# Feed-forward tail: where the base bias is added, how the PSUM output banks are opened, and which engine computes the final layer norm for each token tile

A Trainium2 kernel in raw Bass, reviewed for correctness before it was run.

## The reference

~~~python
import numpy as np
import jax
import jax.numpy as jnp
def _softmax(x, axis=-1):
    return jax.nn.softmax(x, axis=axis)
def _gelu(x):
    return jax.nn.gelu(x, approximate=True)
def _silu(x):
    return jax.nn.silu(x)
def _sigmoid(x):
    return jax.nn.sigmoid(x)
def _layernorm(x, axis=-1, eps=1e-05):
    m = jnp.mean(x, axis=axis, keepdims=True)
    v = jnp.var(x, axis=axis, keepdims=True)
    return (x - m) / jnp.sqrt(v + eps)
def _scatter_add(tgt, idx, src, axis=0):
    return tgt.at[idx].add(src)
def _segment_sum(src, seg, n):
    return jax.ops.segment_sum(src, seg, n)
kernel_name = 'mk_seq_postln_d1_jaxref_r8_3d4cdb'
def setup_inputs(seed: int=0):
    np.random.seed(seed)
    _w = jnp.asarray
    def _L0_attn_setup():
        import jax, jax.numpy as jnp
        import numpy as np
        BATCH, SEQ, HIDDEN = (2, 512, 512)
        HEADS, HEAD_DIM, BLOCK = (32, 128, 32)
        LAYER_IDX, N_LAYERS = (1, 32)
        EPS = 1e-05
        def _decays():
            base = 1.0 / 2.0 ** (8.0 / HEADS)
            exponent = jnp.arange(HEADS, dtype=jnp.float32) + 1.0
            factor = 1.0 - LAYER_IDX / (N_LAYERS - 1 + 1e-05) + 1e-05
            slope = (base ** exponent * factor)[:, None, None]
            r = jnp.arange(BLOCK, dtype=jnp.float32) + 1.0
            q_decay = jnp.exp(-slope * r[:, None])
            k_decay = jnp.exp(-slope * (BLOCK - r)[:, None])
            diff = r[:, None] - r[None, :]
            diag = slope[None] * diff[None, None]
            diag = jnp.where(diag >= 0, -diag, -jnp.inf)
            diag_decay = jnp.exp(diag)
            block_decay = jnp.exp(-slope * BLOCK)
            return (q_decay, k_decay, diag_decay, block_decay)
        key = jax.random.key(seed)
        ks = jax.random.split(key, 5)
        s = 0.02
        return {'hidden_states': jax.random.normal(ks[0], (BATCH, SEQ, HIDDEN), jnp.float32), 'qkv_w': jax.random.normal(ks[1], (3 * HEADS * HEAD_DIM, HIDDEN), jnp.float32) * s, 'out_w': jax.random.normal(ks[2], (HIDDEN, HEADS * HEAD_DIM), jnp.float32) * s, 'gate_w': jax.random.normal(ks[3], (HEADS * HEAD_DIM, HIDDEN), jnp.float32) * s, 'norm_w': jnp.ones((HEADS * HEAD_DIM,), jnp.float32)}
    _L0_attn_in = _L0_attn_setup()
    def _L0_ffn_setup():
        import jax, jax.numpy as jnp
        import numpy as np
        SCALING = 32.0 / 16.0
        key = jax.random.key(seed)
        ks = jax.random.split(key, 7)
        B, T, D, O, R, E = (4, 256, 512, 512, 16, 8)
        x = jax.random.normal(ks[0], (B, T, D), dtype=jnp.float32)
        base_W = jax.random.normal(ks[1], (O, D), dtype=jnp.float32) * D ** (-0.5)
        base_b = jax.random.normal(ks[2], (O,), dtype=jnp.float32) * 0.01
        router_W = jax.random.normal(ks[3], (2 * E - 1, D), dtype=jnp.float32) * D ** (-0.5)
        router_b = jax.random.normal(ks[4], (2 * E - 1,), dtype=jnp.float32) * 0.01
        A = jax.random.normal(ks[5], (E, R, D), dtype=jnp.float32) * D ** (-0.5)
        Bm = jax.random.normal(ks[6], (E, O, R), dtype=jnp.float32) * R ** (-0.5)
        assigned_idx = 0
        others = [i for i in range(E) if i != assigned_idx]
        expert_map = jnp.array([assigned_idx] * E + others, dtype=jnp.int32)
        return {'x': x, 'base_W': base_W, 'base_b': base_b, 'router_W': router_W, 'router_b': router_b, 'A': A, 'B': Bm, 'expert_map': expert_map}
    _L0_ffn_in = _L0_ffn_setup()
    _d = {'L0_attn_hidden_states': _L0_attn_in['hidden_states'], 'L0_attn_qkv_w': _L0_attn_in['qkv_w'], 'L0_attn_out_w': _L0_attn_in['out_w'], 'L0_attn_gate_w': _L0_attn_in['gate_w'], 'L0_attn_norm_w': _L0_attn_in['norm_w'], 'L0_ffn_base_W': _L0_ffn_in['base_W'], 'L0_ffn_base_b': _L0_ffn_in['base_b'], 'L0_ffn_router_W': _L0_ffn_in['router_W'], 'L0_ffn_router_b': _L0_ffn_in['router_b'], 'L0_ffn_A': _L0_ffn_in['A'], 'L0_ffn_B': _L0_ffn_in['B'], 'L0_ffn_expert_map': _L0_ffn_in['expert_map']}
    _x0 = _d['L0_attn_hidden_states']
    _d['L0_attn_hidden_states'] = jax.random.normal(jax.random.fold_in(jax.random.key(seed), 1), (4, 256, 512), dtype=_x0.dtype)
    del _x0
    return _d
def reference(L0_attn_hidden_states, L0_attn_qkv_w, L0_attn_out_w, L0_attn_gate_w, L0_attn_norm_w, L0_ffn_base_W, L0_ffn_base_b, L0_ffn_router_W, L0_ffn_router_b, L0_ffn_A, L0_ffn_B, L0_ffn_expert_map):
    def _L0_attn_ref(hidden_states, qkv_w, out_w, gate_w, norm_w):
        import jax, jax.numpy as jnp
        import numpy as np
        BATCH, SEQ, HIDDEN = (2, 512, 512)
        HEADS, HEAD_DIM, BLOCK = (32, 128, 32)
        LAYER_IDX, N_LAYERS = (1, 32)
        EPS = 1e-05
        def _decays():
            base = 1.0 / 2.0 ** (8.0 / HEADS)
            exponent = jnp.arange(HEADS, dtype=jnp.float32) + 1.0
            factor = 1.0 - LAYER_IDX / (N_LAYERS - 1 + 1e-05) + 1e-05
            slope = (base ** exponent * factor)[:, None, None]
            r = jnp.arange(BLOCK, dtype=jnp.float32) + 1.0
            q_decay = jnp.exp(-slope * r[:, None])
            k_decay = jnp.exp(-slope * (BLOCK - r)[:, None])
            diff = r[:, None] - r[None, :]
            diag = slope[None] * diff[None, None]
            diag = jnp.where(diag >= 0, -diag, -jnp.inf)
            diag_decay = jnp.exp(diag)
            block_decay = jnp.exp(-slope * BLOCK)
            return (q_decay, k_decay, diag_decay, block_decay)
        b, s, _ = hidden_states.shape
        h, d, bs = (HEADS, HEAD_DIM, BLOCK)
        nb = s // bs
        q_decay, k_decay, diag_decay, block_decay = _decays()
        qkv = jax.nn.silu(hidden_states @ qkv_w.T)
        qkv = qkv.reshape(b, s, h, 3, d)
        q = jnp.moveaxis(qkv[:, :, :, 0], 2, 1)
        k = jnp.moveaxis(qkv[:, :, :, 1], 2, 1)
        v = jnp.moveaxis(qkv[:, :, :, 2], 2, 1)
        def to_blocks(x):
            return jnp.moveaxis(x.reshape(b, h, nb, bs, d), 2, 0)
        qb, kb, vb = (to_blocks(q), to_blocks(k), to_blocks(v))
        def step(kv, blk):
            cq, ck, cv = blk
            scores = jnp.einsum('bhnd,bhmd->bhnm', cq, ck) * diag_decay
            intra = jnp.einsum('bhnm,bhmd->bhnd', scores, cv)
            inter = jnp.einsum('bhnd,bhde->bhne', cq * q_decay, kv)
            kv_next = kv * block_decay + jnp.einsum('bhnd,bhne->bhde', ck * k_decay, cv)
            return (kv_next, intra + inter)
        kv0 = jnp.zeros((b, h, d, d), hidden_states.dtype)
        _, out_blocks = jax.lax.scan(step, kv0, (qb, kb, vb))
        attn = jnp.moveaxis(out_blocks, 0, 2)
        attn = attn.reshape(b, h, s, d).transpose(0, 2, 1, 3).reshape(b, s, h * d)
        xf = attn.astype(jnp.float32)
        xf = xf * jax.lax.rsqrt(jnp.mean(xf * xf, axis=-1, keepdims=True) + EPS)
        normed = norm_w * xf.astype(attn.dtype)
        gate = jax.nn.sigmoid(hidden_states @ gate_w.T)
        return gate * normed @ out_w.T
    def _L0_ffn_ref(x, base_W, base_b, router_W, router_b, A, B, expert_map):
        import jax, jax.numpy as jnp
        import numpy as np
        SCALING = 32.0 / 16.0
        E = A.shape[0]
        base_out = jnp.einsum('btd,od->bto', x, base_W) + base_b
        logits = jnp.einsum('btd,nd->btn', x, router_W) + router_b
        probs = jax.nn.softmax(logits, axis=-1)
        topk_p, topk_i = jax.lax.top_k(probs, E)
        mapped = expert_map[topk_i]
        onehot = (mapped[..., None] == jnp.arange(E)).astype(x.dtype)
        w = jnp.einsum('btk,btke->bte', topk_p, onehot)
        h = jnp.einsum('btd,erd->bter', x, A)
        lora = jnp.einsum('bter,eor->bto', h * w[..., None], B) * SCALING
        return base_out + lora
    x = L0_attn_hidden_states
    x = _layernorm(x + _L0_attn_ref(x, L0_attn_qkv_w, L0_attn_out_w, L0_attn_gate_w, L0_attn_norm_w), axis=-1)
    x = _layernorm(x + _L0_ffn_ref(x, L0_ffn_base_W, L0_ffn_base_b, L0_ffn_router_W, L0_ffn_router_b, L0_ffn_A, L0_ffn_B, L0_ffn_expert_map), axis=-1)
    return x
_drawn_inputs = setup_inputs
def setup_inputs(seed=0):
    import zlib
    import numpy as np
    out = dict(_drawn_inputs(seed))
    spreads = {'L0_attn_norm_w': (1.0, 0.2)}
    factors = {'L0_ffn_base_b': 8.0, 'L0_ffn_router_b': 7.134}
    for name, (base, spread) in spreads.items():
        noise = np.random.default_rng([zlib.crc32(name.encode()), seed]).standard_normal(out[name].shape)
        drawn = base * np.exp(spread * noise) if base else spread * noise
        out[name] = jnp.asarray(drawn.astype(out[name].dtype))
    for name, factor in factors.items():
        out[name] = (out[name] * factor).astype(out[name].dtype)
    return out
~~~

## The kernel before

This version passed the check below.

Parts that the change does not touch are left out, as marked.

~~~python
import numpy as np
import concourse.bass as bass
from concourse import mybir
from concourse.alu_op_type import AluOpType as ALU
from contextlib import ExitStack
FP32 = mybir.dt.float32
FP32R = mybir.dt.float32r
I32 = mybir.dt.int32
ACT = mybir.ActivationFunctionType
AX = mybir.AxisListType
P = 128
BATCH, SEQ, HID = 4, 256, 512
TOK = BATCH * SEQ
TT = TOK // P
HEADS, BLOCK = 32, 32
KT = HID // P
HG = 4
GROUPS = HEADS // HG
W = 512
U = 256
SC = SEQ + P
NEXP, NROUTE, RANK = 8, 15, 16
AR = NEXP * RANK + 16
AW = 256
XB = AW - AR
SCALING = 2.0
EPS = 1e-5
QK0, V0, V1, G01, QK1, G23, QK2, QK3 = range(8)
NB = 8
UNIT = {1: 0, 5: 1, 6: 2, 2: 3, 7: 4, 3: 5, 4: 6}
RING = 16
SLOT = {"first_a": 0, "first_b": 4, "qk0": 0, "va": 7, "vb": 14, "oa": 5, "ob": 9, "g01": 13, "qk1": 4, "g23": 11, "qk2": 2, "qk3": 9}
LOADS0 = ["first", "first_a", "first_b", "g01", "qk1", "g23", "qk2", "qk3"]
LOADS = ["qk0", "va", "vb", "oa", "ob", "g01", "qk1", "g23", "qk2", "qk3"]
LAST_GROUP = {"g01": "qk1", "qk1": "qk2", "g23": "qk3", "qk2": "g01", "qk3": "g23"}
STAGED = [0, 3, 5, 7]
TAIL_LOAD = len(LOADS0) + (GROUPS - 1) * len(LOADS)
NLOADS = TAIL_LOAD + 5
TAIL_O, TAIL_BASE = 0, 8
CONSTS = 7
WARMUP = 6
DVE_X = 3
TAIL_BANK = [4, 5, 6, 7, 0, 1, 2, 3]
FFN_BANK = [0, 1, 2, 3, 7, 6, 0, 1]
HT_BANK = [6, 4]
def load_no(g, name):
    if g == 0:
        return LOADS0.index(name)
    return len(LOADS0) + (g - 1) * len(LOADS) + LOADS.index(name)
def block_no(g, place):
    return NB * g + place - G01
def place_of(n):
    return (n + G01) % NB
def group_of(n):
    return (n + G01) // NB
# ... lines 56 to 59 left out
def build(nc, stream, xt, x, decay, norm_w, base_b, lora_router, router_b, expert_map, ident_in, ones_in, fresh_in, out):
    ctx = ExitStack()
    with ctx:
        def sb(name, shape, dt=FP32):
            return ctx.enter_context(nc.sbuf_tensor(name, shape, dt))
        def sem(name):
            return ctx.enter_context(nc.semaphore(name))
# ... lines 67 to 95 left out
        rb = sb("rb", [P, NROUTE])
        emap = sb("emap", [P, NROUTE], I32)
        fresh = sb("fresh", [P, HG * NROUTE])
        route = sb("route", [P, NEXP, NROUTE])
        rms = sb("rms", [P, TT])
        meansq = sb("meansq", [P, TT])
        warm = sb("warm", [P, TT])
        half_power = sb("half_power", [P, TT])
        total = sb("total", [P, 2 * TT])
        stat = sb("stat", [P, 6])
        mv = sb("mv", [P, 2])
        centre = sb("centre", [P, 2 * TT])
        neg_mean = sb("neg_mean", [P, 2 * TT])
        var = sb("var", [P, 2 * TT])
        rstd = sb("rstd", [P, 2 * TT])
        shift = sb("shift", [P, 2 * TT])
        prob = sb("prob", [P, HG, NROUTE])
        red = sb("red", [P, HG])
        top = sb("top", [P, HG, NEXP])
        above = sb("above", [P, HG, NROUTE])
# ... lines 116 to 134 left out
        ps = ctx.enter_context(nc.psum_tensor("ps", [P, 8, W], FP32))
# ... lines 136 to 161 left out
        mean_done, mean2_done = sem("mean_done"), sem("mean2_done")
        route_set = sem("route_set")
        columns_added = sem("columns_added")
        last_stats, last_rstd, last_ready = sem("last_stats"), sem("last_rstd"), sem("last_ready")
        gate_done, yt_hi, yt_lo = sem("gate_done"), sem("yt_hi"), sem("yt_lo")
        ar_hi, ar_lo, b_hi, b_lo = sem("ar_hi"), sem("ar_lo"), sem("b_hi"), sem("b_lo")
        t_out = sem("t_out")
        ss_done, meansq_done, rms_done, power_set = sem("ss_done"), sem("meansq_done"), sem("rms_done"), sem("power_set")
        acc_scaled, last_added, x1_done, var_done = sem("acc_scaled"), sem("last_added"), sem("x1_done"), sem("var_done")
        affine_done, ln1_done, bias_added = sem("affine_done"), sem("ln1_done"), sem("bias_added")
        pool_step = sem("pool_step")
        tr_done, tr_hi, tr_lo = sem("tr_done"), sem("tr_hi"), sem("tr_lo")
        hl_done, shifted, exp_done, hw_done = sem("hl_done"), sem("shifted"), sem("exp_done"), sem("hw_done")
        ht_done, ht_hi, ht_lo = sem("ht_done"), sem("ht_hi"), sem("ht_lo")
        ffn_done, ffn_read, out_ready = sem("ffn_done"), sem("ffn_read"), sem("out_ready")
        dve_step = sem("dve_step")
        block = ctx.enter_context(nc.Block())
        def half(i):
            return slice(i * W, i * W + W)
        def tile(t):
            return slice(t * P, t * P + P)
        def att_banks(e, c0, c1):
# ... lines 184 to 186 left out
        def f32(ap):
            return ap.bitcast(FP32)
        def hl_bank(f, b):
            return ps[:, 6 - 2 * f + b, :].rearrange("p (t n) -> p t n", t=2)
        def v_part(b, tokens, pair):
# ... lines 192 to 243 left out
        def _(sp):
            def block_load(m):
                s = m % 2
                if m >= 2:
                    sp.wait_ge(t_lo, 2 * (m - 2) + 2)
                sp.dma_start(stage[:, s, 0, :], stream[m, :, 0, :]).then_inc(t_in[s], 16)
                sp.dma_start(stage[:, s, 3:8:2, :], stream[m, :, 1:4, :]).then_inc(t_in[s], 16)
            def rows_load(m, n=2):
                s = m % 2
                if m >= 2:
                    sp.wait_ge(t_lo, 2 * (m - 2) + 2)
                sp.dma_start(stage[:, s, 0:n, :], stream[m, :, 0:n, :]).then_inc(t_in[s], 16)
                sp.dma_start(stage[:, s, n:2 * n, :], stream[m, :, n:2 * n, :]).then_inc(t_in[s], 16)
            def load_decay(h):
                if h >= HEADS:
                    return
                if h >= 2:
                    sp.wait_ge(s_full, 2 * (h - 2) + 2)
                sp.dma_start(dec[:, h % 2, :], decay[h]).then_inc(dec_in[h % 2], 16)
            def next_group(g, name):
                if g + 1 < GROUPS:
# ... lines 265 to 267 left out
            def x_load(i):
                sp.dma_start(quad[:, i // 2, half(i % 2)], xt[i // 2, :, half(i % 2)]).then_inc(x_in[i], 16)
            sp.dma_start(stage[:, 0, 0:2, :], stream[0, :, 0:2, :]).then_inc(w_in[0], 16)
            x_load(0)
            x_load(1)
            sp.dma_start(stage[:, 0, 2:4, :], stream[0, :, 2:4, :]).then_inc(w_in[1], 16)
            for i in range(2, 8):
                x_load(i)
# ... lines 276 to 278 left out
            for dst, src in ((nw[:, :], norm_w), (ident[:, :], ident_in), (ones[:, :], ones_in),
                             (rb[:, :], router_b.partition_broadcast(P)),
                             (emap[:, :], expert_map.partition_broadcast(P)),
                             (fresh[:, :], fresh_in.partition_broadcast(P))):
                sp.dma_start(dst, src).then_inc(const_in, 16)
            rows_load(2)
            for g in range(GROUPS):
# ... lines 286 to 298 left out
                next_group(g, "va")
                next_group(g, "vb")
                load_decay(h + 4)
            sp.wait_ge(v_lo, HEADS)
            for t in range(TT):
                sp.dma_start(res[:, t, :], x[tile(t), :]).then_inc(res_in[t], 16)
            rows_load(TAIL_LOAD + 3)
            sp.wait_ge(s_lo, 2 * HEADS)
            sp.dma_start(ar, lora_router).then_inc(ar_in, 16)
            rows_load(TAIL_LOAD + 4, 1)
            sp.wait_ge(sq_added, 2 * HEADS)
            sp.dma_start(bb, base_b.partition_broadcast(P)).then_inc(bias_in, 16)
            for t in range(TT):
                if t < TT - 1:
                    sp.wait_ge(out_ready, t + 1)
                else:
                    sp.wait_ge(last_ready, 1)
                sp.dma_start(out[tile(t), :], acc[:, t, :]).then_inc(stored[t], 16)
            for t in range(TT):
                sp.wait_ge(stored[t], 16)
        @block.scalar
        def _(act):
            def copy(dst, src, **kw):
                return nc.scalar.activation(dst, src, ACT.Copy, **kw)
            def sums_hi(g, name, part):
                m = load_no(g, name)
# ... lines 325 to 328 left out
                for i, (slot, before, n) in enumerate(runs):
                    ins = copy(wh[:, slot:slot + n, :], stage[:, m % 2, u0 + before:u0 + before + n, :])
                    if i == len(runs) - 1:
                        ins.then_inc(t_hi, 1)
            def rows_hi(m, slot, e, head=None):
                act.wait_ge(t_in[m % 2], 32 * ((m + 1) // 2))
                kw = {} if head is None else {"scale": nw[:, head:head + 1]}
# ... lines 336 to 426 left out
            def values_hi(h):
# ... lines 428 to 435 left out
                act.wait_ge(att_done, 2 * h)
                copy(vh[:, :, :], v[:, :, tile(h % HG)]).then_inc(v_hi, 1)
            def scores_hi(h, e):
                act.wait_ge(s_full, 2 * h + e + 1)
# ... lines 440 to 449 left out
            def y_split(g, t):
                act.wait_ge(y_done, 2 * HG * g - (2 if t < 4 else 0) + (1 if t < 4 else 0))
                if t >= 2:
                    act.wait_ge(o_done, TT * (g - 1) + t - 1)
                copy(yh[:, t % 2, :, :], y[:, :, tile(t)]).then_inc(y_hi, 1)
            def next_hi(g, name, part_):
                if g + 1 < GROUPS:
# ... lines 457 to 482 left out
            def x_split(i, place):
                act.wait_ge(x_sum, place + 1)
                copy(xh[:, i - 1, :], y[:, place, :]).then_inc(x_hi, 1)
            def first_weights(e):
                act.wait_ge(w_in[e], 16)
# ... lines 488 to 820 left out
            def lora_weights_hi():
                act.wait_ge(t_in[(TAIL_LOAD + 4) % 2], 32 * ((TAIL_LOAD + 5) // 2))
                act.wait_ge(att_done, 2 * HEADS)
                copy(bch_h, stage[:, (TAIL_LOAD + 4) % 2, 0:2, :].rearrange("p a n -> p (a n)")).then_inc(t_hi, 2)
            def variance(n):
                if n < TT:
                    act.wait_ge(mean_done, n + 1)
# ... lines 828 to 830 left out
                nc.scalar.activation(junk[:, n % TT, :], acc[:, n % TT, :], ACT.Square, scale=HID ** -0.5, bias=centre[:, n:n + 1],
                                     accum_out=var[:, n:n + 1]).then_inc(var_done, 1)
            def normalize(n, done):
                act.wait_ge(affine_done, n + 1)
                nc.scalar.activation(acc[:, n % TT, :], acc[:, n % TT, :], ACT.Identity, scale=rstd[:, n:n + 1],
                                     bias=shift[:, n:n + 1]).then_inc(done, 1)
            def transposed(t):
                act.wait_ge(tr_done, t + 1)
                nc.scalar.activation(xh[:, 0:KT, tile(t)], ps[:, 4 + t % 2, :].rearrange("p (k n) -> p k n", k=KT),
                                     ACT.Copy).then_inc(tr_hi, 1)
            def exponent(f):
                act.wait_ge(shifted, f + 1)
                nc.scalar.activation(prob[:, :, :], prob[:, :, :], ACT.Exp).then_inc(exp_done, 1)
            def lora_transposed(f):
                act.wait_ge(ht_done, f + 1)
                nc.scalar.activation(qh[:, half(f)], ps[:, HT_BANK[f], :], ACT.Copy).then_inc(ht_hi, 1)
            tail_rows_hi(6)
            act.wait_ge(yt_lo, 8)
            variance(0)
            variance(1)
            normalize(0, ln1_done)
# ... lines 852 to 857 left out
            act.wait_ge(ar_in, 16)
            nc.scalar.activation(arh, ar, ACT.Copy).then_inc(ar_hi, 1)
            variance(4)
            normalize(3, ln1_done)
            transposed(1)
            normalize(4, ln1_done)
            transposed(2)
            variance(5)
            normalize(5, ln1_done)
            transposed(3)
            transposed(4)
            variance(6)
            normalize(6, ln1_done)
            variance(7)
            transposed(5)
            normalize(7, ln1_done)
            exponent(0)
            transposed(6)
            transposed(7)
            lora_weights_hi()
            lora_transposed(0)
            exponent(1)
            lora_transposed(1)
            for t in range(4):
                variance(TT + t)
            for t in range(4):
                normalize(TT + t, out_ready)
            for t in range(4, 7):
                variance(TT + t)
            for t in range(4, 7):
                normalize(TT + t, out_ready)
            for i in range(2):
                act.wait_ge(dec_in[i], 16 * (HEADS // 2))
        @block.vector
        def _(dve):
            def minus(dst, full, hi):
                return nc.vector.tensor_tensor(dst, full, f32(hi), ALU.subtract)
            def sums_lo(g, name, part):
                m = load_no(g, name)
                dve.wait_ge(t_hi, 2 * m + (1 if part == "A" else 2))
                u0, u1 = (0, 3) if part == "A" else (3, 7)
                runs = pieces(name, u0, u1)
                for i, (slot, before, n) in enumerate(runs):
                    ins = minus(wl[:, slot:slot + n, :], stage[:, m % 2, u0 + before:u0 + before + n, :],
                                wh[:, slot:slot + n, :])
                    if i == len(runs) - 1:
                        ins.then_inc(t_lo, 1)
            def rows_lo(m, slot, e, head=None):
                dve.wait_ge(t_hi, 2 * m + e + 1)
                full, hi, lo = stage[:, m % 2, 2 * e:2 * e + 2, :], wh[:, slot:slot + 2, :], wl[:, slot:slot + 2, :]
# ... lines 908 to 917 left out
            def c22_add(n):
# ... lines 919 to 922 left out
                if n == block_no(GROUPS - 1, QK3):
                    dve.wait_ge(gate_done, 2)
                nc.vector.tensor_tensor(c22_pre, ps[:, B2, :], p5s, ALU.add).then_inc(c22_added, 1)
            def c12_add(n):
                dve.wait_ge(p_done[3], n + 1)
# ... lines 928 to 930 left out
                if n == block_no(GROUPS - 1, QK3):
                    dve.wait_ge(gate_done, 3)
                nc.vector.tensor_tensor(c12_pre, ps[:, B1, :], p5s, ALU.add).then_inc(c12_added, 1)
            def q0_low(n, h):
                dve.wait_ge(q0_hi, h + 1)
# ... lines 936 to 949 left out
            def values_lo(h):
                dve.wait_ge(v_hi, h + 1)
                minus(vl[:, :, :], v[:, :, tile(h % HG)], vh[:, :, :]).then_inc(v_lo, 1)
            def mask(h, e):
                i = 2 * h + e
# ... lines 955 to 974 left out
            def gated(h, e):
# ... lines 976 to 983 left out
                nc.vector.scalar_tensor_tensor(out=dst, in0=dst, scalar=1.0, in1=att_banks(e, 0, SEQ),
                                               op0=ALU.add, op1=ALU.mult).then_inc(y_done, 1)
            def y_low(g, t):
                dve.wait_ge(y_hi, TT * (g - 1) + t + 1)
                minus(yl[:, t % 2, :, :], y[:, :, tile(t)], yh[:, t % 2, :, :]).then_inc(y_lo, 1)
            def out_add(g, t):
                dve.wait_ge(o_done, TT * (g - 1) + t + 1)
# ... lines 991 to 1002 left out
            def tail_rows_lo(i):
                rows_lo(TAIL_LOAD + i // 2, 2 * i, i % 2, HEADS - HG + i if i < 4 else None)
            def x_low(i, dst, hi):
                dve.wait_ge(x_hi, i + 1)
                nc.vector.scalar_tensor_tensor(out=dst, in0=quad[:, i // 2, half(i % 2)], scalar=-1.0, in1=f32(hi),
                                               op0=ALU.mult, op1=ALU.subtract).then_inc(x_lo, 1)
            def x_sums():
                a11, a12, a21, a22 = (quad[:, i, :] for i in range(4))
                nc.vector.tensor_tensor(y[:, 0, :], a21, a22, ALU.subtract).then_inc(x_sum, 1)
                dve.wait_ge(x_sum, 1)
                nc.vector.tensor_tensor(y[:, 1, :], a11, y[:, 0, :], ALU.subtract).then_inc(x_sum, 1)
                nc.vector.tensor_tensor(y[:, 2, :], a21, a11, ALU.subtract).then_inc(x_sum, 1)
                dve.wait_ge(x_sum, 2)
                nc.vector.tensor_tensor(y[:, 3, :], a12, y[:, 1, :], ALU.subtract).then_inc(x_sum, 1)
            def x_sum_low(i, place):
                dve.wait_ge(x_hi, 9 + place)
                minus(xl[:, i - 1, :], y[:, place, :], xh[:, i - 1, :]).then_inc(x_lo, 1)
            def first_weights(e):
                dve.wait_ge(t_hi, e + 1)
                minus(w0l[:, 2 * e:2 * e + 2, :], stage[:, 0, 2 * e:2 * e + 2, :], w0h[:, 2 * e:2 * e + 2, :])\
                    .then_inc(t_lo, 1)
            def first_low(lo, full, hi, hi_done, place, lo_done):
                dve.wait_ge(hi_done, 1)
                dve.wait_ge(d_out, place)
                minus(lo, full, hi).then_inc(lo_done, 1)
            def first_group():
                first_weights(0)
# ... lines 1030 to 1335 left out
            steps = [0]
            def link(ins):
                steps[0] += 1
                ins.then_inc(dve_step, 1)
                dve.wait_ge(dve_step, steps[0])
            def scaled(t):
# ... lines 1342 to 1344 left out
                nc.vector.scalar_tensor_tensor(out=acc[:, t, :], in0=acc[:, t, :], scalar=rms[:, t:t + 1],
                                               in1=res[:, t, :], op0=ALU.mult, op1=ALU.add).then_inc(acc_scaled, 1)
            def first_residual(t):
                if t < DVE_X:
                    dve.wait_ge(last_added, t + 1)
                    dve.wait_ge(res_in[t], 16)
                    nc.vector.scalar_tensor_tensor(out=acc[:, t, :], in0=acc[:, t, :], scalar=rms[:, t:t + 1],
                                                   in1=res[:, t, :], op0=ALU.mult, op1=ALU.add,
                                                   accum_out=total[:, t:t + 1]).then_inc(x1_done, 1)
                else:
                    dve.wait_ge(t_out, t + 1)
                    dve.wait_ge(acc_scaled, t + 1 - DVE_X)
                    nc.vector.scalar_tensor_tensor(out=acc[:, t, :], in0=ps[:, TAIL_BANK[t], :],
                                                   scalar=rms[:, t:t + 1], in1=acc[:, t, :],
                                                   op0=ALU.mult, op1=ALU.add,
                                                   accum_out=total[:, t:t + 1]).then_inc(x1_done, 1)
            def transposed(t):
                dve.wait_ge(tr_hi, t + 1)
                minus(xl[:, 0:KT, tile(t)], ps[:, 4 + t % 2, :].rearrange("p (k n) -> p k n", k=KT),
                      xh[:, 0:KT, tile(t)]).then_inc(tr_lo, 1)
            each = [P, HG, NROUTE]
            def router_logits(f):
# ... lines 1367 to 1372 left out
                nc.vector.tensor_tensor(prob[:, :, :], prob[:, :, :], red[:, :].unsqueeze(2).broadcast_to(each),
                                        ALU.subtract).then_inc(shifted, 1)
            def router_top(f):
                dve.wait_ge(exp_done, f + 1)
# ... lines 1377 to 1382 left out
            def router_weights(f):
# ... lines 1384 to 1397 left out
                link(nc.vector.tensor_tensor(wexp[:, :, :, :],
                                             prob[:, :, :].unsqueeze(2).broadcast_to([P, HG, NEXP, NROUTE]),
                                             route[:, :, :].unsqueeze(1).broadcast_to([P, HG, NEXP, NROUTE]), ALU.mult))
                link(nc.vector.tensor_reduce(wsum[:, :, :], wexp[:, :, :, :], AX.X, ALU.add))
                for b in range(2):
                    two = slice(2 * b, 2 * b + 2)
                    nc.vector.tensor_tensor(
                        hw[:, two, :].rearrange("p t (e r) -> p t e r", e=NEXP),
                        hl_bank(f, b)[:, :, 0:NEXP * RANK].rearrange("p t (e r) -> p t e r", e=NEXP),
                        wsum[:, two, :].unsqueeze(3).broadcast_to([P, 2, NEXP, RANK]), ALU.mult).then_inc(hw_done, 1)
            def first_columns(f):
                dve.wait_ge(bias_added, HG * f + HG)
                for b in range(2):
                    t = HG * f + 2 * b
                    nc.vector.tensor_tensor(acc[:, t:t + 2, 0:XB], acc[:, t:t + 2, 0:XB], hl_bank(f, b)[:, :, AR:AW],
                                            ALU.add).then_inc(columns_added, 1)
            def lora_transposed(f):
                dve.wait_ge(ht_hi, f + 1)
                minus(ql[:, half(f)], ps[:, HT_BANK[f], :], qh[:, half(f)]).then_inc(ht_lo, 1)
            def second_residual(t):
                dve.wait_ge(ffn_done, t + 1)
                dve.wait_ge(bias_added, t + 1)
                dve.wait_ge(columns_added, t // 2 + 1)
                if t == TT - 1:
                    nc.vector.tensor_tensor(acc[:, t, :], acc[:, t, :], ps[:, FFN_BANK[t], :], ALU.add)\
                        .then_inc(ffn_read, 1)
                    return
                nc.vector.scalar_tensor_tensor(out=acc[:, t, :], in0=ps[:, FFN_BANK[t], :], scalar=1.0, in1=acc[:, t, :],
                                               op0=ALU.mult, op1=ALU.add, accum_out=total[:, TT + t:TT + t + 1])\
                    .then_inc(ffn_read, 1)
            def second_centre(t):
                n = TT + t
                dve.wait_ge(ffn_read, t + 1)
                nc.vector.tensor_scalar(centre[:, n:n + 1], total[:, n:n + 1], -1.0 / HID ** 1.5, None, ALU.mult)\
                    .then_inc(mean2_done, 1)
            def last_addition(t):
                dve.wait_ge(t_out, t + 1)
                dve.wait_ge(o_added, (GROUPS - 1) * TT)
                nc.vector.tensor_tensor(acc[:, t, :], acc[:, t, :], ps[:, TAIL_BANK[t], :], ALU.add)\
                    .then_inc(last_added, 1)
            dve.wait_ge(rms_done, 1)
            last_addition(0)
            first_residual(0)
            last_addition(1)
            first_residual(1)
# ... lines 1443 to 1449 left out
            dve.wait_ge(ar_hi, 1)
            minus(arl, ar, arh).then_inc(ar_lo, 1)
            scaled(5)
            first_residual(5)
# ... lines 1454 to 1459 left out
            scaled(7)
            transposed(3)
            first_residual(7)
            tail_rows_lo(6)
            tail_rows_lo(7)
            transposed(4)
            transposed(5)
            dve.wait_ge(route_set, NEXP)
            router_logits(0)
            transposed(6)
            router_top(0)
            transposed(7)
            router_weights(0)
            first_columns(0)
            dve.wait_ge(t_hi, 2 * NLOADS)
            minus(bch_l, stage[:, (TAIL_LOAD + 4) % 2, 0:2, :].rearrange("p a n -> p (a n)"), bch_h).then_inc(t_lo, 2)
            router_logits(1)
            lora_transposed(0)
            router_top(1)
            router_weights(1)
            first_columns(1)
            second_residual(0)
            second_residual(1)
            second_centre(0)
            second_centre(1)
            lora_transposed(1)
            second_residual(2)
            second_residual(3)
            second_centre(2)
            second_centre(3)
            for t in range(4, TT - 1):
                second_residual(t)
                if t > 4:
                    second_centre(t - 1)
            second_centre(TT - 2)
            second_residual(TT - 1)
            dve.wait_ge(ffn_read, TT)
            link(nc.vector.bn_stats(stat[:, :], acc[:, TT - 1, :]))
            nc.vector.bn_aggr(mv[:, :], stat[:, :]).then_inc(last_stats, 1)
            dve.wait_ge(last_rstd, 1)
            nc.vector.tensor_scalar(acc[:, TT - 1, :], acc[:, TT - 1, :], mv[:, 0:1], rstd[:, 2 * TT - 1:2 * TT],
                                    ALU.subtract, ALU.mult).then_inc(last_ready, 1)
        @block.gpsimd
        def _(pool):
            steps = [0]
            def link(ins):
                steps[0] += 1
                ins.then_inc(pool_step, 1)
                pool.wait_ge(pool_step, steps[0])
            def means(n, m=1):
                tiles = slice(n, n + m)
                if n < TT:
                    pool.wait_ge(x1_done, n + m)
                    nc.gpsimd.tensor_scalar(centre[:, tiles], total[:, tiles], -1.0 / HID ** 1.5, None, ALU.mult)\
                        .then_inc(mean_done, 1)
                else:
                    pool.wait_ge(ffn_read, n - TT + m)
                nc.gpsimd.tensor_scalar(neg_mean[:, tiles], total[:, tiles], -1.0 / HID, None, ALU.mult)
            def affine(n, m=1):
                pool.wait_ge(var_done, n + m)
                tiles = slice(n, n + m)
                link(nc.gpsimd.tensor_scalar(var[:, tiles], var[:, tiles], EPS, None, ALU.add))
                link(nc.gpsimd.tensor_tensor(rstd[:, tiles], var[:, tiles], half_power[:, 0:m], ALU.pow))
                nc.gpsimd.tensor_tensor(shift[:, tiles], neg_mean[:, tiles], rstd[:, tiles], ALU.mult)\
                    .then_inc(affine_done, m)
            def add_bias(t):
                pool.wait_ge(bias_in, 16)
                pool.wait_ge(tr_done, t + 1)
                nc.gpsimd.tensor_tensor(acc[:, t, :], acc[:, t, :], bb, ALU.add).then_inc(bias_added, 1)
            parts = [0]
            def sums(g, name):
                m = load_no(g, name)
                s = m % 2
                pool.wait_ge(t_in[s], 32 * ((m + 1) // 2))
                nc.gpsimd.tensor_tensor(stage[:, s, 1:5:3, :], stage[:, s, 0:6:5, :],
                                        stage[:, s, 7:8, :].broadcast_to([P, 2, U]), ALU.add).then_inc(t_part, 1)
                pool.wait_ge(t_part, parts[0] + 1)
                nc.gpsimd.tensor_tensor(stage[:, s, 2, :], stage[:, s, 1, :], stage[:, s, 5, :], ALU.add)\
                    .then_inc(t_part, 1)
                pool.wait_ge(t_part, parts[0] + 2)
                parts[0] += 2
                nc.gpsimd.tensor_tensor(stage[:, s, 6, :], stage[:, s, 2, :], stage[:, s, 3, :], ALU.add)\
# ... lines 1542 to 1545 left out
            def add_squares(h, e):
                pool.wait_ge(sq_done, 2 * h + e + 1)
                if h == 0:
                    pool.wait_ge(sqacc_zero, 1)
                else:
                    pool.wait_ge(sq_added, 2 * (h - 1) + e + 1)
                nc.gpsimd.tensor_tensor(sqacc[:, e, :], sqacc[:, e, :], sq[:, :], ALU.add).then_inc(sq_added, 1)
            nc.gpsimd.memset(half_power[:, :], -0.5).then_inc(power_set, 1)
            nc.gpsimd.memset(sqacc[:, :, :], 0.0).then_inc(sqacc_zero, 1)
            sums(0, "g01")
            pool.wait_ge(x_lo, 12)
            nc.gpsimd.memset(acc[:, :, :], 0.0).then_inc(acc_zero, 1)
            pool.wait_ge(const_in, 16 * (CONSTS - 1))
            for e in range(NEXP):
                nc.gpsimd.tensor_scalar(route[:, e, :], emap[:, :], float(e), SCALING, ALU.is_equal, ALU.mult)\
                    .then_inc(route_set, 1)
            for g in range(GROUPS):
# ... lines 1563 to 1588 left out
                add_squares(h + 1, 1)
            pool.wait_ge(power_set, 1)
            pool.wait_ge(meansq_done, 1)
            nc.gpsimd.tensor_tensor(rms[:, :], meansq[:, :], half_power[:, :], ALU.pow).then_inc(rms_done, 1)
            means(0)
            for t in range(4):
                means(t + 1)
                affine(t)
            affine(4)
            for t in range(5, TT):
                means(t)
                affine(t)
            for t in range(TT):
                add_bias(t)
            for n, m in ((8, 2), (10, 2), (12, 2), (14, 1)):
                means(n, m)
                affine(n, m)
            pool.wait_ge(last_stats, 1)
            link(nc.gpsimd.tensor_scalar(mv[:, 1:2], mv[:, 1:2], EPS, None, ALU.add))
            nc.gpsimd.tensor_tensor(rstd[:, 2 * TT - 1:2 * TT], mv[:, 1:2], half_power[:, 0:1], ALU.pow)\
                .then_inc(last_rstd, 1)
        @block.tensor
        def _(pe):
            def mm3(dst, wt, mv_, start, stop):
                nc.tensor.matmul(dst, wt[0], mv_[0], start=start, stop=False)
                nc.tensor.matmul(dst, wt[0], mv_[1], start=False, stop=False)
                return nc.tensor.matmul(dst, wt[1], mv_[0], start=False, stop=stop)
            def mm3_onto(dst, wt, mv_, start, stop):
                nc.tensor.matmul(dst, wt[0], mv_[0], start=start, stop=False, skip_group_check=True)
                nc.tensor.matmul(dst, wt[0], mv_[1], start=False, stop=False, skip_group_check=True)
                return nc.tensor.matmul(dst, wt[1], mv_[0], start=False, stop=stop, skip_group_check=True)
# ... lines 1620 to 1635 left out
            NAMES = {QK0: "qk0", G01: "g01", QK1: "qk1", G23: "g23", QK2: "qk2", QK3: "qk3"}
            def product(i, bank, n, start=False, stop=False):
                b = place_of(n)
                if b in (V0, V1):
# ... lines 1640 to 1912 left out
            LAST = block_no(GROUPS - 1, QK3)
            def tail_output(t, heads):
                bank = TAIL_BANK[t]
                if heads[0] == 0:
                    pe.wait_ge(yt_lo, 2 if t < 4 else 4)
                    pe.wait_ge(t_lo, 2 * TAIL_LOAD + 2)
                    if bank >= S_B:
                        pe.wait_ge(y_done, 2 * HEADS - (bank < S_B + 2))
# ... lines 1921 to 1928 left out
                for hh in heads:
                    if hh == 2:
                        pe.wait_ge(yt_lo, 6 if t < 4 else 8)
                        pe.wait_ge(t_lo, 2 * TAIL_LOAD + 4)
                    row = TAIL_O + 2 * hh
                    last = mm3(ps[:, bank, :], (yt[hh][0][:, tile(t)], yt[hh][1][:, tile(t)]),
# ... lines 1935 to 1944 left out
            def transposed(t):
                pe.wait_ge(ln1_done, t + 1)
                if t >= 2:
                    pe.wait_ge(tr_lo, t - 1)
                for k in range(KT):
                    last = nc.tensor.transpose(ps[:, 4 + t % 2, tile(k)], acc[:, t, tile(k)], ident[:, :])
                last.then_inc(tr_done, 1)
            def router_and_lora(f):
                if f:
                    pe.wait_ge(tr_lo, TT)
                else:
                    pe.wait_ge(x1_done, 4)
                pe.wait_ge(ar_lo, 1)
                for q in range(4):
                    t = 4 * f + q
                    pe.wait_ge(tr_lo, t + 1)
                    for k in range(KT):
                        last = mm3(hl_bank(f, q // 2)[:, q % 2, :], (xh[:, k, tile(t)], xl[:, k, tile(t)]),
                                   (arh[:, k, :], arl[:, k, :]), k == 0, k == KT - 1)
                last.then_inc(hl_done, 1)
            def mm3_first(bank, wt, hi, lo):
                nc.tensor.matmul(ps[:, bank, :], wt[0], hi, start=True, stop=False, skip_group_check=True)
                nc.tensor.matmul(ps[:, bank, XB:W], wt[0], lo[:, XB:W], start=False, stop=False, skip_group_check=True)
                nc.tensor.matmul(ps[:, bank, XB:W], wt[1], hi[:, XB:W], start=False, stop=False, skip_group_check=True)
            def base(t):
                pe.wait_ge(tr_lo, t + 1)
                if t == 0:
                    pe.wait_ge(t_lo, 2 * NLOADS - 2)
                if t < 4:
                    pe.wait_ge(x1_done, t + 5)
                elif t == 4:
                    pe.wait_ge(columns_added, 2)
                elif t == 5:
                    pe.wait_ge(ht_lo, 1)
                else:
                    pe.wait_ge(ffn_read, t - 5)
                for k in range(KT):
                    row = TAIL_BASE + 2 * k
                    hi, lo = [w[:, row:row + 2, :].rearrange("p a n -> p (a n)") for w in (wh, wl)]
                    if k == 0:
                        mm3_first(FFN_BANK[t], (xh[:, k, tile(t)], xl[:, k, tile(t)]), hi, lo)
                    else:
                        mm3_onto(ps[:, FFN_BANK[t], XB:W], (xh[:, k, tile(t)], xl[:, k, tile(t)]), (hi[:, XB:W], lo[:, XB:W]),
                                 False, False)
            def lora(t):
                if t == 0:
                    pe.wait_ge(t_lo, 2 * NLOADS)
                mm3_onto(ps[:, FFN_BANK[t], :], (qh[:, tile(t)], ql[:, tile(t)]), (bch_h, bch_l),
                    False, True).then_inc(ffn_done, 1)
            def lora_transposed(f):
                pe.wait_ge(hw_done, 2 * f + 2)
                pe.wait_ge(columns_added, 2 * f + 1)
                for q in range(4):
                    last = nc.tensor.transpose(ps[:, HT_BANK[f], tile(q)], hw[:, q, :], ident[:, :])
# ... lines 1999 to 2044 left out
def kernel(L0_attn_hidden_states, L0_attn_qkv_w, L0_attn_out_w, L0_attn_gate_w, L0_attn_norm_w, L0_ffn_base_W,
# ... lines 2046 to 2113 left out
    args = {n: nc.dram_tensor(n, a.shape, mybir.dt.from_np(a.dtype), kind="ExternalInput").ap()
            for n, a in arrays.items()}
    out = nc.dram_tensor("out", (TOK, HID), FP32, kind="ExternalOutput").ap()
# ... lines 2117 to 2120 left out
~~~

## The change

The base bias of every token tile but tile 5 leaves the GpSimd queue. For seven of the eight token tiles ScalarE copies `bb` into the tile's feed-forward PSUM bank, and the base and LoRA matmuls accumulate onto it without a start flag. Tile 5, whose bank last held transposes, is still opened with a start matmul and gets its bias through `acc`. The final layer norms of tiles 5 and 6 move to `bn_stats` on VectorE, and the ScalarE, VectorE and GpSimd tails are reordered to shorten the last stretch.

~~~diff
--- before.py
+++ after.py
@@ -42,8 +42,10 @@
 DVE_X = 3
 TAIL_BANK = [4, 5, 6, 7, 0, 1, 2, 3]
 FFN_BANK = [0, 1, 2, 3, 7, 6, 0, 1]
 HT_BANK = [6, 4]
+STATS = 5
+OPENED = 5
 def load_no(g, name):
     if g == 0:
         return LOADS0.index(name)
     return len(LOADS0) + (g - 1) * len(LOADS) + LOADS.index(name)
@@ -101,10 +103,10 @@
         meansq = sb("meansq", [P, TT])
         warm = sb("warm", [P, TT])
         half_power = sb("half_power", [P, TT])
         total = sb("total", [P, 2 * TT])
-        stat = sb("stat", [P, 6])
-        mv = sb("mv", [P, 2])
+        stat = sb("stat", [P, TT - STATS, 6])
+        mv = sb("mv", [P, TT - STATS, 2])
         centre = sb("centre", [P, 2 * TT])
         neg_mean = sb("neg_mean", [P, 2 * TT])
         var = sb("var", [P, 2 * TT])
         rstd = sb("rstd", [P, 2 * TT])
@@ -167,9 +169,9 @@
         ar_hi, ar_lo, b_hi, b_lo = sem("ar_hi"), sem("ar_lo"), sem("b_hi"), sem("b_lo")
         t_out = sem("t_out")
         ss_done, meansq_done, rms_done, power_set = sem("ss_done"), sem("meansq_done"), sem("rms_done"), sem("power_set")
         acc_scaled, last_added, x1_done, var_done = sem("acc_scaled"), sem("last_added"), sem("x1_done"), sem("var_done")
-        affine_done, ln1_done, bias_added = sem("affine_done"), sem("ln1_done"), sem("bias_added")
+        affine_done, ln1_done, bias_set, bias_added = sem("affine_done"), sem("ln1_done"), sem("bias_set"), sem("bias_added")
         pool_step = sem("pool_step")
         tr_done, tr_hi, tr_lo = sem("tr_done"), sem("tr_hi"), sem("tr_lo")
         hl_done, shifted, exp_done, hw_done = sem("hl_done"), sem("shifted"), sem("exp_done"), sem("hw_done")
         ht_done, ht_hi, ht_lo = sem("ht_done"), sem("ht_hi"), sem("ht_lo")
@@ -304,16 +306,16 @@
                 sp.dma_start(res[:, t, :], x[tile(t), :]).then_inc(res_in[t], 16)
             rows_load(TAIL_LOAD + 3)
             sp.wait_ge(s_lo, 2 * HEADS)
             sp.dma_start(ar, lora_router).then_inc(ar_in, 16)
-            rows_load(TAIL_LOAD + 4, 1)
             sp.wait_ge(sq_added, 2 * HEADS)
             sp.dma_start(bb, base_b.partition_broadcast(P)).then_inc(bias_in, 16)
+            rows_load(TAIL_LOAD + 4, 1)
             for t in range(TT):
-                if t < TT - 1:
+                if t < STATS:
                     sp.wait_ge(out_ready, t + 1)
                 else:
-                    sp.wait_ge(last_ready, 1)
+                    sp.wait_ge(last_ready, t - STATS + 1)
                 sp.dma_start(out[tile(t), :], acc[:, t, :]).then_inc(stored[t], 16)
             for t in range(TT):
                 sp.wait_ge(stored[t], 16)
         @block.scalar
@@ -837,8 +839,18 @@
             def transposed(t):
                 act.wait_ge(tr_done, t + 1)
                 nc.scalar.activation(xh[:, 0:KT, tile(t)], ps[:, 4 + t % 2, :].rearrange("p (k n) -> p k n", k=KT),
                                      ACT.Copy).then_inc(tr_hi, 1)
+            def bias(t):
+                if t < 4:
+                    act.wait_ge(x1_done, t + 5)
+                elif t == 4:
+                    act.wait_ge(hw_done, 2)
+                    act.wait_ge(columns_added, 2)
+                else:
+                    act.wait_ge(ffn_read, t - 5)
+                act.wait_ge(bias_in, 16)
+                nc.scalar.activation(ps[:, FFN_BANK[t], :], bb, ACT.Copy).then_inc(bias_set, 1)
             def exponent(f):
                 act.wait_ge(shifted, f + 1)
                 nc.scalar.activation(prob[:, :, :], prob[:, :, :], ACT.Exp).then_inc(exp_done, 1)
             def lora_transposed(f):
@@ -866,27 +878,36 @@
             normalize(5, ln1_done)
             transposed(3)
             transposed(4)
             variance(6)
+            bias(0)
+            bias(1)
             normalize(6, ln1_done)
             variance(7)
+            bias(2)
             transposed(5)
             normalize(7, ln1_done)
+            bias(3)
             exponent(0)
             transposed(6)
             transposed(7)
             lora_weights_hi()
+            bias(4)
             lora_transposed(0)
             exponent(1)
+            bias(6)
+            variance(TT)
             lora_transposed(1)
-            for t in range(4):
-                variance(TT + t)
-            for t in range(4):
-                normalize(TT + t, out_ready)
-            for t in range(4, 7):
-                variance(TT + t)
-            for t in range(4, 7):
-                normalize(TT + t, out_ready)
+            bias(7)
+            variance(TT + 1)
+            normalize(TT, out_ready)
+            variance(TT + 2)
+            normalize(TT + 1, out_ready)
+            variance(TT + 3)
+            normalize(TT + 2, out_ready)
+            variance(TT + 4)
+            normalize(TT + 3, out_ready)
+            normalize(TT + 4, out_ready)
             for i in range(2):
                 act.wait_ge(dec_in[i], 16 * (HEADS // 2))
         @block.vector
         def _(dve):
@@ -1405,9 +1426,11 @@
                         hw[:, two, :].rearrange("p t (e r) -> p t e r", e=NEXP),
                         hl_bank(f, b)[:, :, 0:NEXP * RANK].rearrange("p t (e r) -> p t e r", e=NEXP),
                         wsum[:, two, :].unsqueeze(3).broadcast_to([P, 2, NEXP, RANK]), ALU.mult).then_inc(hw_done, 1)
             def first_columns(f):
-                dve.wait_ge(bias_added, HG * f + HG)
+                dve.wait_ge(tr_done, HG * f + HG)
+                if f == OPENED // HG:
+                    dve.wait_ge(bias_added, 1)
                 for b in range(2):
                     t = HG * f + 2 * b
                     nc.vector.tensor_tensor(acc[:, t:t + 2, 0:XB], acc[:, t:t + 2, 0:XB], hl_bank(f, b)[:, :, AR:AW],
                                             ALU.add).then_inc(columns_added, 1)
@@ -1415,11 +1438,10 @@
                 dve.wait_ge(ht_hi, f + 1)
                 minus(ql[:, half(f)], ps[:, HT_BANK[f], :], qh[:, half(f)]).then_inc(ht_lo, 1)
             def second_residual(t):
                 dve.wait_ge(ffn_done, t + 1)
-                dve.wait_ge(bias_added, t + 1)
                 dve.wait_ge(columns_added, t // 2 + 1)
-                if t == TT - 1:
+                if t >= STATS:
                     nc.vector.tensor_tensor(acc[:, t, :], acc[:, t, :], ps[:, FFN_BANK[t], :], ALU.add)\
                         .then_inc(ffn_read, 1)
                     return
                 nc.vector.scalar_tensor_tensor(out=acc[:, t, :], in0=ps[:, FFN_BANK[t], :], scalar=1.0, in1=acc[:, t, :],
@@ -1429,8 +1451,16 @@
                 n = TT + t
                 dve.wait_ge(ffn_read, t + 1)
                 nc.vector.tensor_scalar(centre[:, n:n + 1], total[:, n:n + 1], -1.0 / HID ** 1.5, None, ALU.mult)\
                     .then_inc(mean2_done, 1)
+            def statistics(t):
+                dve.wait_ge(ffn_read, t + 1)
+                link(nc.vector.bn_stats(stat[:, t - STATS, :], acc[:, t, :]))
+                nc.vector.bn_aggr(mv[:, t - STATS, :], stat[:, t - STATS, :]).then_inc(last_stats, 1)
+            def second_norm(t):
+                dve.wait_ge(last_rstd, 1 if t < TT - 1 else 2)
+                nc.vector.tensor_scalar(acc[:, t, :], acc[:, t, :], mv[:, t - STATS, 0:1], rstd[:, TT + t:TT + t + 1],
+                                        ALU.subtract, ALU.mult).then_inc(last_ready, 1)
             def last_addition(t):
                 dve.wait_ge(t_out, t + 1)
                 dve.wait_ge(o_added, (GROUPS - 1) * TT)
                 nc.vector.tensor_tensor(acc[:, t, :], acc[:, t, :], ps[:, TAIL_BANK[t], :], ALU.add)\
@@ -1465,41 +1495,37 @@
             transposed(4)
             transposed(5)
             dve.wait_ge(route_set, NEXP)
             router_logits(0)
+            first_columns(0)
             transposed(6)
             router_top(0)
             transposed(7)
             router_weights(0)
-            first_columns(0)
             dve.wait_ge(t_hi, 2 * NLOADS)
             minus(bch_l, stage[:, (TAIL_LOAD + 4) % 2, 0:2, :].rearrange("p a n -> p (a n)"), bch_h).then_inc(t_lo, 2)
             router_logits(1)
+            first_columns(1)
             lora_transposed(0)
             router_top(1)
             router_weights(1)
-            first_columns(1)
-            second_residual(0)
-            second_residual(1)
-            second_centre(0)
-            second_centre(1)
+            for t in range(4):
+                second_residual(t)
+                if t:
+                    second_centre(t - 1)
+            second_centre(3)
             lora_transposed(1)
-            second_residual(2)
-            second_residual(3)
-            second_centre(2)
-            second_centre(3)
-            for t in range(4, TT - 1):
-                second_residual(t)
-                if t > 4:
-                    second_centre(t - 1)
-            second_centre(TT - 2)
-            second_residual(TT - 1)
-            dve.wait_ge(ffn_read, TT)
-            link(nc.vector.bn_stats(stat[:, :], acc[:, TT - 1, :]))
-            nc.vector.bn_aggr(mv[:, :], stat[:, :]).then_inc(last_stats, 1)
-            dve.wait_ge(last_rstd, 1)
-            nc.vector.tensor_scalar(acc[:, TT - 1, :], acc[:, TT - 1, :], mv[:, 0:1], rstd[:, 2 * TT - 1:2 * TT],
-                                    ALU.subtract, ALU.mult).then_inc(last_ready, 1)
+            second_residual(4)
+            second_residual(5)
+            second_centre(4)
+            statistics(5)
+            second_residual(6)
+            statistics(6)
+            second_residual(7)
+            statistics(7)
+            second_norm(5)
+            second_norm(6)
+            second_norm(7)
         @block.gpsimd
         def _(pool):
             steps = [0]
             def link(ins):
@@ -1521,12 +1547,8 @@
                 link(nc.gpsimd.tensor_scalar(var[:, tiles], var[:, tiles], EPS, None, ALU.add))
                 link(nc.gpsimd.tensor_tensor(rstd[:, tiles], var[:, tiles], half_power[:, 0:m], ALU.pow))
                 nc.gpsimd.tensor_tensor(shift[:, tiles], neg_mean[:, tiles], rstd[:, tiles], ALU.mult)\
                     .then_inc(affine_done, m)
-            def add_bias(t):
-                pool.wait_ge(bias_in, 16)
-                pool.wait_ge(tr_done, t + 1)
-                nc.gpsimd.tensor_tensor(acc[:, t, :], acc[:, t, :], bb, ALU.add).then_inc(bias_added, 1)
             parts = [0]
             def sums(g, name):
                 m = load_no(g, name)
                 s = m % 2
@@ -1597,17 +1619,25 @@
             affine(4)
             for t in range(5, TT):
                 means(t)
                 affine(t)
-            for t in range(TT):
-                add_bias(t)
-            for n, m in ((8, 2), (10, 2), (12, 2), (14, 1)):
-                means(n, m)
-                affine(n, m)
-            pool.wait_ge(last_stats, 1)
-            link(nc.gpsimd.tensor_scalar(mv[:, 1:2], mv[:, 1:2], EPS, None, ALU.add))
-            nc.gpsimd.tensor_tensor(rstd[:, 2 * TT - 1:2 * TT], mv[:, 1:2], half_power[:, 0:1], ALU.pow)\
-                .then_inc(last_rstd, 1)
+            def root(t, n):
+                i = t - STATS
+                pool.wait_ge(last_stats, i + n)
+                link(nc.gpsimd.tensor_scalar(mv[:, i:i + n, 1], mv[:, i:i + n, 1], EPS, None, ALU.add))
+                nc.gpsimd.tensor_tensor(rstd[:, TT + t:TT + t + n], mv[:, i:i + n, 1], half_power[:, 0:n], ALU.pow)\
+                    .then_inc(last_rstd, 1)
+            pool.wait_ge(bias_in, 16)
+            pool.wait_ge(tr_done, OPENED + 1)
+            pool.wait_ge(hw_done, 2)
+            nc.gpsimd.tensor_tensor(acc[:, OPENED, :], acc[:, OPENED, :], bb, ALU.add).then_inc(bias_added, 1)
+            for t in range(4):
+                means(TT + t)
+                affine(TT + t)
+            means(TT + 4)
+            affine(TT + 4)
+            root(5, 2)
+            root(7, 1)
         @block.tensor
         def _(pe):
             def mm3(dst, wt, mv_, start, stop):
                 nc.tensor.matmul(dst, wt[0], mv_[0], start=start, stop=False)
@@ -1958,10 +1988,10 @@
                 for q in range(4):
                     t = 4 * f + q
                     pe.wait_ge(tr_lo, t + 1)
                     for k in range(KT):
-                        last = mm3(hl_bank(f, q // 2)[:, q % 2, :], (xh[:, k, tile(t)], xl[:, k, tile(t)]),
-                                   (arh[:, k, :], arl[:, k, :]), k == 0, k == KT - 1)
+                        last = mm3_onto(hl_bank(f, q // 2)[:, q % 2, :], (xh[:, k, tile(t)], xl[:, k, tile(t)]),
+                                        (arh[:, k, :], arl[:, k, :]), k == 0 and q % 2 == 0, k == KT - 1)
                 last.then_inc(hl_done, 1)
             def mm3_first(bank, wt, hi, lo):
                 nc.tensor.matmul(ps[:, bank, :], wt[0], hi, start=True, stop=False, skip_group_check=True)
                 nc.tensor.matmul(ps[:, bank, XB:W], wt[0], lo[:, XB:W], start=False, stop=False, skip_group_check=True)
@@ -1969,24 +1999,20 @@
             def base(t):
                 pe.wait_ge(tr_lo, t + 1)
                 if t == 0:
                     pe.wait_ge(t_lo, 2 * NLOADS - 2)
-                if t < 4:
-                    pe.wait_ge(x1_done, t + 5)
-                elif t == 4:
-                    pe.wait_ge(columns_added, 2)
-                elif t == 5:
+                if t == OPENED:
                     pe.wait_ge(ht_lo, 1)
                 else:
-                    pe.wait_ge(ffn_read, t - 5)
+                    pe.wait_ge(bias_set, t + 1 if t < OPENED else t)
                 for k in range(KT):
                     row = TAIL_BASE + 2 * k
                     hi, lo = [w[:, row:row + 2, :].rearrange("p a n -> p (a n)") for w in (wh, wl)]
-                    if k == 0:
+                    if t == OPENED and k == 0:
                         mm3_first(FFN_BANK[t], (xh[:, k, tile(t)], xl[:, k, tile(t)]), hi, lo)
-                    else:
-                        mm3_onto(ps[:, FFN_BANK[t], XB:W], (xh[:, k, tile(t)], xl[:, k, tile(t)]), (hi[:, XB:W], lo[:, XB:W]),
-                                 False, False)
+                        continue
+                    mm3_onto(ps[:, FFN_BANK[t], XB:W], (xh[:, k, tile(t)], xl[:, k, tile(t)]), (hi[:, XB:W], lo[:, XB:W]),
+                             False, False)
             def lora(t):
                 if t == 0:
                     pe.wait_ge(t_lo, 2 * NLOADS)
                 mm3_onto(ps[:, FFN_BANK[t], :], (qh[:, tile(t)], ql[:, tile(t)]), (bch_h, bch_l),
~~~

## The check

The check is the build for the chip, then a run in the instruction-level simulator with its race detector on. The run must end, and the outputs must be finite and agree with the reference within bounds. The ways it can end:

A. it passes
B. a data race: two accesses to the same memory (SBUF, PSUM or DRAM) that nothing orders, a PSUM bank conflict among them
C. a semaphore race: a wait that different increments can meet, or an increment or clear that is not ordered with a wait and can change what the wait sees
D. deadlock or hang: instructions wait on each other for ever, whether the build finds the cycle, the simulator stops, or the run times out
E. NaN or inf turns up in an output or on the way
F. wrong values: finite, but they differ from the reference by more than the check allows
G. a read of memory that was never written or still holds another tile's data, or an access out of bounds
H. the build refuses the kernel: no space, an operand or instruction that the hardware rules do not allow, or a check of the builder such as low-precision accumulation
I. the chip stops the program with an error

## The review, before the run

**Seeded accumulation (highest risk).** `bias(t)` writes PSUM from ScalarE, and `base(t)` then runs with `start=False` from its first matmul. By the Trainium skill's PSUM page, engine writes do not change the written bits, so each seed survives only where all 512 columns already have the bit set.
- Banks 0–3 (t = 0..3): the last writer is `tail_output` for tiles 4..7, on the full `ps[:, bank, :]`. All bits are set.
- Bank 7 (t = 4): the last writer is `router_and_lora(0)`, q = 2 and 3, 256 columns each. Under the old flags, q = 3's start would have cleared the bits of columns 0–255. The new `k == 0 and q % 2 == 0` starts once per bank. q = 3 finds clear bits, overwrites and sets them, so all 512 are set.
- Bank 6 (t = 5): four transposes precede it, so its bits cannot be relied on. `mm3_first` is kept for this tile.
- Banks 0 and 1 again (t = 6, 7): no start has run there since the tail, so the bits are still set.

The seed covers columns 0..511. Base matmuls add to `XB:W`, LoRA adds to the whole bank, and the first 112 base columns still arrive through `first_columns`. Each tile gets the bias exactly once, with tile 5 taking it in `acc`.

**Bank reuse before the seed.**
- t < 4: `x1_done >= t+5` covers `first_residual(t+4)`, the last reader.
- t = 4: `first_columns(0)` now precedes `router_weights(0)`, so `columns_added >= 2` alone would be too weak. `act.wait_ge(hw_done, 2)` is added and closes it.
- t = 6, 7: `ffn_read >= 1` and `>= 2`.
- `bias_set` counts 1..5 for tiles 0–4, then 6 and 7. PE waits `t + 1 if t < OPENED else t`, giving 1..5, 6, 7. These match.

**acc.**
- `first_columns(f)` now waits `tr_done >= 4` or `>= 8` directly, so the transposes have read `acc`.
- GpSimd's add to tile 5 waits `tr_done >= 6`. VectorE waits `bias_added >= 1` before `first_columns(1)`, which orders `second_residual(5)` too.

**Last norms.**
- `last_stats` reaches 3. `root(5,2)` waits 2 and `root(7,1)` waits 3.
- `last_rstd` 1 releases tiles 5 and 6; 2 releases tile 7. `last_ready` 1..3 matches `t - STATS + 1`.
- `root(5,2)` spans `mv` words 1..3 and tile 7's `bn_aggr` writes words 4 and 5, so they are disjoint.
- The `bn_stats` to `bn_aggr` hazard is held by `link`.

**First five norms.** `var_done` and `affine_done` run to 13, `mean2_done` to 5, `out_ready` to 5. Every wait is reached.

**Deadlock.**
- `bias(0)` needs `bias_in`. That DMA now comes before `rows_load(TAIL_LOAD + 4, 1)` and needs only `s_lo`, `sq_added` and earlier loads.
- GpSimd's `hw_done >= 2` depends on `router_weights(0)`, which needs nothing later from GpSimd.
- `bias(3)` follows ScalarE `transposed(5)`, so PE must issue `transposed(5)` before `base(3)`.
- `bias(7)` follows ScalarE `lora_transposed(1)`, so PE must issue its `lora_transposed(1)` before `base(7)`. The PE call order is not shown. The old waits fit this order but do not prove it.
- `bias(4)` follows `transposed(7)`. The old `base(4)` already needed that through `columns_added`.

**Memory.** `bb` may share storage with another buffer. Its `sq_added` wait is kept, which fits the square scratch buffer. It loses only the incidental `t_lo` wait of the row load. `junk` slots were already overwritten by the first-pass `variance`. `stat` and `mv` grow by 64 bytes per partition.

**Build and numerics.** Copying fp32 `bb` to fp32 PSUM is legal on ScalarE. `mv[:, i:i+n, 1]` has shape `[P, n]`, matching `rstd` and `half_power`. The bias stays exact fp32.

Least trusted: the seed in bank 7, which depends on bits left by the router matmuls, and after it the unseen PE order around `base(7)`.

A 74%, B 7%, C 1%, D 7%, E 1%, F 6%, G 1%, H 2%, I 1%.

Forecast: A.

## The result

The version passed the check. It also gave the right result on a Trainium2 chip.

## Why

The run decides that the version passes. The lines explain why. No run with one of them taken out is shown, so every slip named below was not run.

**The seed in bank 7.** `bias(4)` copies `bb` into `FFN_BANK[4]`, bank 7, and `base(4)` then accumulates without a start flag. The Trainium skill's PSUM page says ScalarE writes leave the written bits alone, and that a matmul without the start flag adds where the bit is set and overwrites where it is clear. The seed therefore needs all 512 bits set.

`hl_bank(0, 1)` is bank 7. It takes tiles q = 2 and q = 3, 256 columns each. The start flag is now `k == 0 and q % 2 == 0`. The q = 2 start clears the bank's written bits, not its data, and its matmuls set the bits of columns 0–255. The q = 3 matmuls find 256–511 clear, overwrite them and set them.

Under the old flag `k == 0`, the start at q = 3 would have cleared the bits of 0–255 again. That did no harm while `base(4)` opened the bank itself. With a seed, tile 4 would have lost its bias in columns 0–255: `base` would have overwritten from `XB` = 112 up, and `lora` below it.

**The other seeds.** Banks 0–3 were last written over their full width, in `last = mm3(ps[:, bank, :], ...`. Tiles 6 and 7 use banks 0 and 1 again, where no start has run since. Bank 6 held transposes, so tile 5 keeps `mm3_first` and takes its bias in `acc`.

**Overwriting a bank that still has readers.** `first_columns(0)` now precedes `router_weights(0)` on VectorE. `columns_added` at 2 thus no longer shows that the LoRA part of bank 7 has been read. `act.wait_ge(hw_done, 2)` in `bias(4)` closes this. Without it the copy could have landed before the `hw` multiply read columns 0–127 and 256–383 of the bank.

For tiles 0–3, `act.wait_ge(x1_done, t + 5)` covers the last reader, `first_residual(t + 4)`. For tiles 6 and 7, `act.wait_ge(ffn_read, t - 5)` covers `second_residual(0)` and `second_residual(1)`.

**The skipped tile in the count.** ScalarE calls `bias` for 0, 1, 2, 3, 4, 6, 7, so `bias_set` runs 1 to 7. PE waits `t + 1 if t < OPENED else t`, which gives 1–5, 6 and 7. With plain `t + 1`, tile 7 would wait for 8 and PE would never go on.

**The bias in `acc`.** GpSimd adds to tile 5 after `tr_done` reaches 6. `first_columns(1)` waits for `bias_added`. `second_residual(5)` waits for `columns_added` at 3, so its own bias wait could go.

**Last norms.** `last_stats` reaches 3, and `root` waits for 2 and then 3. `last_rstd` at 1 releases tiles 5 and 6, and at 2 releases tile 7. `root(5, 2)` touches `mv` words 1 and 3, while tile 7's `bn_aggr` writes words 4 and 5.

**Not settled by the text.** PE's call order is in lines left out. ScalarE issues `bias(7)` after its `lora_transposed(1)`, and `base(7)` needs `bias(7)`. PE must therefore issue its `lora_transposed(1)` before `base(7)`. That the run ended shows there is no cycle; the printed lines alone do not.

## On a chip

A simulator pass depends on the simulator's model of the written bits and of bank conflicts, while the Trainium skill's PSUM page says that on trn2 a wrong bit gives wrong numbers without an error and that two engines in one bank and quadrant at once collide. Here the result states that a Trainium2 chip also gave the right output; how many runs that was is not shown.

## The review in hindsight

The forecast was right. The deciding step was tracing the bits bank by bank, above all "The new `k == 0 and q % 2 == 0` starts once per bank", which ties a flag change in the router matmuls to a seed written much later. The second was noticing that moving `first_columns(0)` earlier weakens `columns_added >= 2`, and finding `act.wait_ge(hw_done, 2)` as the line that closes it. The `bias_set` count with tile 5 skipped was worked out in full.

The review left the PE order around `base(7)` open and said so. With those lines left out it could not have closed that point, and the 7% it gave to deadlock is in keeping. No real flaw stands out.

## What to carry to other kernels

When an engine other than TensorE seeds a PSUM bank and matmuls accumulate onto it, trace the written bits of every column back to the last matmuls in that bank, start flags of packed neighbours included. When a step is moved earlier, look again at every wait on its semaphore, since the count may have stood in for work that used to come before it. When one trip is left out of a counted sequence, recount the waits of the trips after it.
